# A change to a kernel

A Trainium2 kernel in raw Bass. Each change is traced through the code before it is run; then its result is given, and at the end why.

## The inputs

The reference program's inputs, by name, type and shape:

~~~text
L0_attn_x: float32 [2, 1024, 128]
L0_attn_w_dw: float32 [128, 3]
L0_attn_w_pw: float32 [128, 128]
L0_attn_w_qkv: float32 [384, 128]
L0_attn_w_o: float32 [128, 128]
L0_attn_w_gate: float32 [128, 128]
L0_attn_b_gate: float32 [128]
L0_attn_ln_g: float32 [128]
L0_attn_ln_b: float32 [128]
L0_attn_w_moe_gate: float32 [4, 128]
L0_attn_w1: float32 [4, 512, 128]
L0_attn_b1: float32 [4, 512]
L0_attn_w2: float32 [4, 128, 512]
L0_attn_b2: float32 [4, 128]
L0_ffn_wg: float32 [128, 8]
L0_ffn_w_gate: float32 [8, 128, 512]
L0_ffn_w_down: float32 [8, 512, 128]
L0_c: float32 [2, 128]
L0_wmod: float32 [128, 768]
~~~

## The kernel

This version passes the check below. Parts that the changes do not touch are left out, as marked.

~~~python
from contextlib import ExitStack
import concourse.bass as bass
from concourse import mybir
F32 = mybir.dt.float32
F32R = mybir.dt.float32r
BF16 = mybir.dt.bfloat16
U32 = mybir.dt.uint32
ALU = mybir.AluOpType
ACT = mybir.ActivationFunctionType
AX = mybir.AxisListType
P = 128
BATCH, SEQ, D = 2, 1024, 128
TOKENS = BATCH * SEQ
TILES = TOKENS // P
BT = 4
NBLK = TILES // BT
W = BT * P
TPB = SEQ // P
BPB = SEQ // W
HEADS = 16
DH = D // HEADS
# ... lines 22 to 24 left out
E1 = 4
FC = 4
E2 = 8
# ... lines 28 to 40 left out
def block_kernel(nc, x, small, proj, wmod, w1, w2, b2, w_up, w_down, const, cmask, out):
    with ExitStack() as ctx:
        def sb(name, shape, dt=F32):
            return ctx.enter_context(nc.sbuf_tensor(name, shape, dt))
        def sem(name):
            return ctx.enter_context(nc.semaphore(name))
# ... lines 47 to 49 left out
        ps = ctx.enter_context(nc.psum_tensor("ps", [P, 8, 512], F32))
        B_D, B_Q, B_KV, B_M, B_UP, B_DN = 0, 1, 2, 4, (5, 6), 7
# ... lines 52 to 63 left out
        wst = sb("wst", [P, E1, W])
        w1h, w1l = sb("w1h", [P, E1, W], F32R), sb("w1l", [P, E1, W], F32R)
        wuh, wul = sb("wuh", [P, E1, W], F32R), sb("wul", [P, E1, W], F32R)
        x_sb = sb("x_sb", [P, TILES, D])
        x2 = sb("x2", [P, TILES, D])
        h3r = sb("h3r", [P, TILES, ROW])
        h3 = h3r[:, :, 0:D]
# ... lines 71 to 73 left out
        xh = sb("xh", [P, BT, D])
        xm = sb("xm", [P, BT, D])
# ... lines 76 to 91 left out
        h2T = sb("h2T", [P, W])
        h2h, h2l = sb("h2h", [P, 2, W], F32R), sb("h2l", [P, 2, W], F32R)
        hid = sb("hid", [P, 2, FC, W])
        acc = sb("acc", [P, BT, D])
        gwT = sb("gwT", [P, P])
        gwp = sb("gwp", [P, 2, P])
        h3T = sb("h3T", [P, W])
        st = sb("st", [P, BT, 6])
# ... lines 100 to 105 stand in the diff
        scb = sb("scb", [P, 2, P])
        modT = sb("modT", [P, 2, 2])
        hbg = sb("hbg", [P, 1])
        modb = sb("modb", [P, BATCH, 4, D])
# ... lines 110 to 118 left out
        before = sb("before", [P, TILES + 1, 2 * E2], BF16)
# ... lines 120 to 130 left out
        back = wide[:, 0:TILES * 2 * D].rearrange("p (k t d) -> p k t d", t=TILES, k=2)
        def rows(e):
            return phi[:, e % 2].rearrange("p t d -> p (t d)")[:, 0:BT * ROW].rearrange("p (t d) -> p t d", t=BT)
        L = lambda n: [sem(f"{n}_{i}") for i in range(NBLK)]
# ... lines 135 to 141 stand in the diff
        modb_ready, rot0_ready, exp0_ready, phi0_ready = (
            sem(n) for n in ("modb_ready", "rot0_ready", "exp0_ready", "phi0_ready"))
        dve_step, pool_step, act_step = sem("dve_step"), sem("pool_step"), sem("act_step")
        var_ready = [sem(f"var{i}_ready") for i in range(3)]
        rstd_ready = [sem(f"rstd{i}_ready") for i in range(3)]
        xh_ready, hT_ps, hT_ready, conv0_ready, conv_ready, pw_ps, x1_ready, diff_ready = (
            sem(n) for n in ("xh_ready", "hT_ps", "hT_ready", "conv0_ready", "conv_ready", "pw_ps", "x1_ready",
                             "diff_ready"))
        qkv_ps, qkv_ready, rot_parts, rot_ready, exp_ready, phi_ready = (
            sem(n) for n in ("qkv_ps", "qkv_ready", "rot_parts", "rot_ready", "exp_ready", "phi_ready"))
        kv_ready, cum_ps, tail_ps, qT_ps, qT_ready, cum_read, tail_read, state_ready, att_ready, attT_ps, attT_ready = (
            sem(n) for n in ("kv_ready", "cum_ps", "tail_ps", "qT_ps", "qT_ready", "cum_read", "tail_read",
                             "state_ready", "att_ready", "attT_ps", "attT_ready"))
# ... lines 155 to 163 stand in the diff
                             "onehot_ready", "pos_ps", "dest_ready"))
        total_ps, count_ready, scattered = (sem(n) for n in ("total_ps", "count_ready", "scattered"))
        moved = [sem(f"moved_{e}") for e in range(E2)]
        rows_in = [sem(f"rows_in_{e}") for e in range(E2)]
        rowsT_ps, rowsT_hi, rowsT_lo, eup_ps, ehid_ready, edown_ps, eout_ready, back_i_ready = (
            sem(n) for n in ("rowsT_ps", "rowsT_hi", "rowsT_lo", "eup_ps", "ehid_ready", "edown_ps", "eout_ready",
                             "back_i_ready"))
        chosen_written = [sem(f"chosen_written_{i}") for i in range(2)]
# ... lines 172 to 184 stand in the diff
            o = pad + (blk % BPB) * W
            return ap[:, blk // BPB, o:o + W]
# ... lines 187 to 191 left out
        def up_weights(k):
            return (wuh, wul) if k // E1 == 1 else (w1h, w1l)
        def tiles(ap, blk):
            return ap[:, blk * BT:(blk + 1) * BT]
        def xstage(e):
            return (xh if e % 2 == 0 else xm)[:]
        def gelus(act, e):
            for c in range(FC):
# ... lines 200 to 203 left out
                if e < 2 and c == 0:
                    act.wait_ge(down_ps, NBLK * E1)
# ... lines 206 to 208 left out
        def _(sp):
            xv = x.rearrange("b (t p) d -> p (b t) d", p=P)
            ov = out.rearrange("b (t p) d -> p (b t) d", p=P)
            sp.dma_start(tiles(x_sb, 0), tiles(xv, 0)).then_inc(x_in[0], 16)
            sp.dma_start(s_sb[:], small).then_inc(small_in, 16)
# ... lines 214 to 222 stand in the diff
            sp.dma_start(wd_sb[:], w_down).then_inc(wd_in, 16)
            sp.wait_ge(zero_ready, 1)
            for e in range(E2):
                sp.dma_start(line2[e * LINE2:e * LINE2 + CAP, :].rearrange("(p r) d -> p (r d)", p=P),
                             zero[:, 0:BT * ROW]).then_inc(zeroed, 16)
            cz = chosen[0:2 * TOKENS, :].rearrange("(p r) d -> p (r d)", p=P)
            for i in range(BT):
                sp.dma_start(cz[:, i * 1024:(i + 1) * 1024], zero).then_inc(zeroed, 16)
            for half in range(2):
                sp.wait_ge(w_split, E1 * (half + 1))
                sp.dma_start(wst[:], w_up[:, half * E1:(half + 1) * E1, :]).then_inc(wst_in[1 + half], 16)
# ... lines 234 to 260 left out
        def _(pool):
            g = nc.gpsimd
            n = [0]
            def step(ins):
                n[0] += 1
                ins.then_inc(pool_step, 1)
                return n[0]
# ... lines 268 to 271 left out
            for par in range(2):
                for j in range(BT):
                    last = g.memset(vx[:, par, j, DH * HEADS:NH9], 1.0)
            last.then_inc(v_ones, 1)
            pool.wait_ge(pool_step, a)
# ... lines 277 to 294 stand in the diff
                if blk >= 1:
# ... lines 296 to 301 stand in the diff
                g.tensor_tensor(a, a, rot_b[:], ALU.add).then_inc(rot_ready, 1)
            def outer(t):
                blk, j = t // BT, t % BT
                wait_phi(pool, t)
                if t == 0:
                    pool.wait_ge(v_ones, 1)
                    pool.wait_ge(qkv_ready, 1)
                else:
                    pool.wait_ge(qkv_ready, BT * blk + BT)
# ... lines 311 to 314 left out
                v_ = vx[:, blk % 2, j, :].rearrange("p (m h) -> p m h", m=M1)[:, :, :, None] \
                    .broadcast_to([P, M1, HEADS, DH])
                o_ = kv[:, t % 2, :].rearrange("p (m h d) -> p m h d", m=M1, h=HEADS)
                g.tensor_tensor(o_, k_, v_, ALU.mult).then_inc(kv_ready, 1)
            def scatter(k, t):
# ... lines 320 to 326 stand in the diff
                if f == 3 and live(b + 1):
# ... lines 328 to 350 stand in the diff
                pool.wait_ge(eout_ready, e + 1)
                for j in range(BT):
# ... lines 353 to 355 left out
        def _(act):
            a_ = nc.scalar
# ... lines 358 to 363 stand in the diff
                if blk == 0:
                    act.wait_ge(mod_ready, 1)
                    act.wait_ge(pads_ready, 1)
                a_.activation(cols(hT, blk, 2), ps[:, B_D, :], ACT.Identity, bias=modT[:, 0, b:b + 1],
                              scale=modT[:, 1, b:b + 1]).then_inc(hT_ready, 1)
                act.wait_ge(hT_ready, blk + 1)
# ... lines 370 to 373 left out
            def qkv_evac(t):
# ... lines 375 to 385 left out
            def phi_exp(blk):
                act.wait_ge(rot_ready, blk + 1)
                if blk >= 1:
                    act.wait_ge(phi_ready, blk)
                a_.activation(rot_b[:], phi[:, blk % 2], ACT.Exp)
                a_.activation(qk[:], phi[:, blk % 2], ACT.Relu).then_inc(exp_ready, 1)
# ... lines 392 to 408 left out
            def x2_evac(blk):
                act.wait_ge(x2_ps, blk + 1)
                a_.activation(tiles(x2, blk), ps[:, B_D, :].rearrange("p (t d) -> p t d", t=BT), ACT.Copy) \
                    .then_inc(x2_ready, 1)
            def h2T_evac(blk):
                act.wait_ge(h2T_ps, blk + 1)
# ... lines 415 to 422 stand in the diff
            def gwT_evac(blk):
                act.wait_ge(gwT_ps, blk + 1)
                if blk >= 1:
                    act.wait_ge(b2_ps, blk)
                a_.activation(gwT[:], ps[:, B_D, 0:P], ACT.Copy).then_inc(gwT_ready, 1)
            def silu(u):
                e = u // FC
                act.wait_ge(up_ps, u + 1)
# ... lines 431 to 433 left out
                a_.activation(hid[:, e % 2, u % FC, :], ps[:, B_UP[u % 2], :], ACT.Silu,
                              bias=s_sb[:, c:c + 1]).then_inc(hid_ready, 1)
            def h3T_evac(blk):
                act.wait_ge(h3T_ps, blk + 1)
                if blk >= 1:
                    act.wait_ge(route_ps, blk)
                a_.activation(h3T[:], ps[:, B_D, :], ACT.Copy).then_inc(h3T_ready, 1)
# ... lines 441 to 447 stand in the diff
            a_.activation(rot_b[:, 0], phi[:, 0, 0], ACT.Exp)
            a_.activation(qk[:, 0], phi[:, 0, 0], ACT.Relu).then_inc(exp0_ready, 1)
            qkv_evac(2)
            qkv_evac(3)
            act.wait_ge(rot_ready, 1)
            a_.activation(rot_b[:, 1:], phi[:, 0, 1:], ACT.Exp)
            a_.activation(qk[:, 1:], phi[:, 0, 1:], ACT.Relu).then_inc(exp_ready, 1)
            for s in range(STEPS):
                b, f = divmod(s, BT)
                e = s - LAG
                def silus(c0):
                    if 0 <= e < NBLK * E1:
                        for c in range(c0, c0 + 2):
                            silu(e * FC + c)
                def query(s):
                    if s < TILES:
                        qT_evac(s)
                def attended(s):
# ... lines 466 to 471 stand in the diff
                        gwT_evac(b - 2)
                    attended(s)
                    if live(b - 1):
                        gate_evac(b - 1)
# ... lines 476 to 515 stand in the diff
                    act.wait_ge(eup_ps, FC * (e - 1))
                a_.activation(h2h[:, e % 2, :], ps[:, e % 2, :], ACT.Copy).then_inc(rowsT_hi, 1)
# ... lines 518 to 521 left out
        def _(dve):
            v = nc.vector
            n = [0]
            def step(ins):
                n[0] += 1
                ins.then_inc(dve_step, 1)
                return n[0]
            def after(k=None):
                dve.wait_ge(dve_step, n[0] if k is None else k)
            v.memset(hT[:, :, 0:2], 0.0).then_inc(pads_ready, 1)
            statistics = []
            def stats(i, blk, src):
                if statistics:
                    dve.wait_ge(*statistics[-1])
                statistics.append((var_ready[i], blk + 1))
                for j in range(BT):
                    step(v.bn_stats(st[:, j, :], src[:, j, :]))
                after()
# ... lines 540 to 552 stand in the diff
                v.tensor_scalar(hbg[:], s_sb[:, S_BG:S_BG + 1], 0.5, None, ALU.mult)
                dve.wait_ge(mod_ps, 1)
                v.tensor_copy(modT[:, 0, :], ps[:, B_D, 0:2])
                v.tensor_scalar(modT[:, 1, :], ps[:, B_D, 2:4], 1.0, None, ALU.add).then_inc(mod_ready, 1)
            def modulation_rows():
                dve.wait_ge(mod_ps, 2)
                for b in range(BATCH):
                    last = v.tensor_copy(modb[:, b].rearrange("p m d -> p (m d)"), ps[:, B_UP[b], :])
                last.then_inc(modb_ready, 1)
            def residual_scales():
                dve.wait_ge(modb_ready, 1)
                v.tensor_scalar(modb[:, :, 2, :], modb[:, :, 2, :], 1.0, None, ALU.add)
                for m in (0, 3):
# ... lines 566 to 574 left out
                    step(v.tensor_scalar(t0, t0, -1.0, None, ALU.add))
                    after()
                    step(v.tensor_tensor(s, t0, t1, ALU.mult))
                    after()
# ... lines 579 to 588 stand in the diff
                step(v.scalar_tensor_tensor(conv[:], h[:, 1:1 + W], s_sb[:, S_DW + 1:S_DW + 2], conv[:],
                                            ALU.mult, ALU.add))
                after()
                v.scalar_tensor_tensor(conv[:], h[:, 2:2 + W], s_sb[:, S_DW + 2:S_DW + 3], conv[:],
                                       ALU.mult, ALU.add).then_inc(conv_ready, 1)
            def residual1(blk):
                dve.wait_ge(pw_ps, blk + 1)
                ins = v.tensor_tensor(cols(x1T, blk, 1), ps[:, B_D, :], cols(hT, blk, 2), ALU.add)
                if blk % BPB == 0:
                    step(ins)
                    after()
                    ins = v.tensor_copy(x1T[:, blk // BPB, 0:1], x1T[:, blk // BPB, 1:2])
                ins.then_inc(x1_ready, 1)
            def rotate(blk):
                dve.wait_ge(qkv_ready, BT * blk + BT)
                dve.wait_ge(phi_ready, blk)
                if blk >= 2:
                    dve.wait_ge(tail_ps, BT * (blk - 1))
                    dve.wait_ge(kv_ready, BT * (blk - 1))
                rotated(blk, 0, BT).then_inc(rot_parts, 1)
            def rotated(blk, j0, j1):
                nj = j1 - j0
                i = (blk % BPB * BT + j0) * DH
                cs, sn = (c_sb[:, c + i:c + i + nj * DH].rearrange("p (t e) -> p t e", t=nj)[:, :, None, :]
                          .broadcast_to([P, nj, 2 * HEADS, DH]) for c in (C_COS, C_SIN))
                q4 = qk[:, j0:j1].rearrange("p t (h e) -> p t h e", e=DH)
                v.tensor_tensor(phi[:, blk % 2, j0:j1].rearrange("p t (h e) -> p t h e", e=DH), q4, cs, ALU.mult)
                pair = lambda ap: ap.rearrange("p t h (f two) -> p t h f two", two=2)
                return v.tensor_tensor(pair(rot_b[:, j0:j1].rearrange("p t (h e) -> p t h e", e=DH)),
                                       pair(q4)[:, :, :, :, ::-1], pair(sn), ALU.mult)
            def first_features():
                dve.wait_ge(qkv_ready, 1)
# ... lines 621 to 631 stand in the diff
                dve.wait_ge(exp_ready, 1)
                v.scalar_tensor_tensor(phi[:, 0, 1:], rot_b[:, 1:], 1.0, qk[:, 1:], ALU.min, ALU.add) \
                    .then_inc(phi_ready, 1)
            def feature(blk):
                dve.wait_ge(exp_ready, blk + 1)
                v.scalar_tensor_tensor(phi[:, blk % 2], rot_b[:], 1.0, qk[:], ALU.min, ALU.add).then_inc(phi_ready, 1)
            def attend(t):
# ... lines 639 to 657 left out
                if first:
                    r, ins = 0, v.tensor_copy(rden[:, 1, 0:1], nd[:, 0, 0:1])
                else:
                    r, ins = 1, v.tensor_tensor(nd[:, 1, :], ps[:, B_M, D:D + NH9], nd[:, 0, :], ALU.add)
# ... lines 662 to 672 left out
            def state_add(t):
# ... lines 674 to 676 left out
                v.tensor_tensor(state[:], gtmp[:, 0, 0:2].rearrange("p a d -> p (a d)")[:, 0:NH9], state[:],
                                ALU.add).then_inc(state_ready, 1)
            def residual2(blk):
# ... lines 680 to 682 left out
                step(v.scalar_tensor_tensor(x2T[:], gate[:], 1.0, ps[:, B_D, :], ALU.add, ALU.mult))
                after()
                v.scalar_tensor_tensor(x2T[:], x2T[:], 0.5, cols(x1T, blk, 1), ALU.mult, ALU.add) \
                    .then_inc(x2T_ready, 1)
# ... lines 687 to 703 stand in the diff
                lp = ps[:, B_D, 0:BT * E1].rearrange("p (t e) -> p t e", t=BT)
                step(v.tensor_reduce(sm_r[:, 0, :], lp, AX.X, ALU.max))
                after()
                v.tensor_tensor(sm[:], lp, sm_r[:, 0, :, None].broadcast_to([P, BT, E1]), ALU.subtract) \
                    .then_inc(mix_shift, 1)
            def mix_b(blk):
                dve.wait_ge(mix_exp, blk + 1)
# ... lines 711 to 715 left out
                    dve.wait_ge(v_ones, 1)
                v.tensor_tensor(gwp[:, blk % 2, 0:BT * E1].rearrange("p (t e) -> p t e", t=BT), sm[:],
# ... lines 718 to 723 stand in the diff
            def add_expert(e):
                dve.wait_ge(down_ps, e + 1)
                for j in range(BT):
                    c = j * E1 + e % E1
                    last = v.scalar_tensor_tensor(acc[:, j, :], ps[:, mix_bank(e), j * D:(j + 1) * D], gwp[:, e // E1 % 2, c:c + 1],
                                                  acc[:, j, :], ALU.mult, ALU.add)
                last.then_inc(down_added, 1)
                dve.wait_ge(down_added, e + 1)
            def residual3(blk):
                b = blk // BPB
                step(v.tensor_tensor(acc[:], acc[:], modb[:, b, 0, None, :].broadcast_to([P, BT, D]), ALU.mult))
                after()
                step(v.tensor_tensor(tiles(x_sb, blk), acc[:], tiles(x_sb, blk), ALU.add))
                after()
            def norm3(blk):
# ... lines 739 to 745 left out
                for j in range(BT):
                    t = BT * blk + j
                    last = v.scalar_tensor_tensor(h3[:, t, :], h3[:, t, :], rstd[2][:, t:t + 1], modb[:, b, 1, :],
# ... lines 749 to 752 left out
            def route_a(blk):
                dve.wait_ge(route_ps, blk + 1)
                step(v.tensor_copy(lg[:], ps[:, B_D, 0:BT * E2].rearrange("p (t e) -> p t e", t=BT)))
                after()
                step(v.tensor_reduce(rs[:, 0, :], lg[:], AX.X, ALU.max))
                after()
                v.tensor_tensor(gt_[:], lg[:], bc(rs[:, 0, :]), ALU.subtract).then_inc(route_shift, 1)
# ... lines 760 to 841 left out
            def row_addresses(e):
# ... lines 843 to 849 left out
                step(v.tensor_tensor(row_w[:, e, :], addr[:, 2, :], w_first, ALU.add))
                after()
                v.tensor_copy(back_i[:, e, :], addr[:, 3, :]).then_inc(back_i_ready, 1)
                dve.wait_ge(back_i_ready, e + 1)
# ... lines 854 to 860 stand in the diff
            for s in range(STEPS):
# ... lines 862 to 919 stand in the diff
                if e >= 2:
                    dve.wait_ge(eup_ps, FC * (e - 1))
                v.tensor_tensor(h2l[:, e % 2, :], ps[:, e % 2, :], h2h[:, e % 2, :].bitcast(F32), ALU.subtract) \
# ... lines 923 to 926 left out
            for e in range(E2):
# ... lines 928 to 933 left out
                for j in range(BT):
                    last = v.tensor_scalar(xstage(e)[:, j, :], ps[:, 6 + e % 2, j * D:(j + 1) * D],
# ... lines 936 to 946 left out
        def _(pe):
            m = nc.tensor
            freed = {}
            def claim(bank, reader, count):
                if bank in freed:
                    pe.wait_ge(*freed[bank])
                freed[bank] = (reader, count)
            def mm(o, l, r, start=True, stop=True):
                return m.matmul(o, l, r, start=start, stop=stop)
            def modulation():
# ... lines 957 to 959 left out
                for i in range(2):
                    last = mm(ps[:, B_D, 2 * i:2 * i + 2], wmod_sb[:, i * D:(i + 1) * D], scT[:])
                last.then_inc(mod_ps, 1)
            def modulation_rows():
                pe.wait_ge(scb_ready, 1)
                for b in range(BATCH):
                    last = mm(ps[:, B_UP[b], :], scb[:, b, :], wmod_sb[:, 2 * D:6 * D])
                last.then_inc(mod_ps, 1)
                freed[B_UP[0]] = freed[B_UP[1]] = (modb_ready, 1)
            def transposes(bank, src, src_ready, count, done, reader):
                pe.wait_ge(src_ready, count)
                claim(bank, reader, count)
                for j in range(BT):
                    last = m.transpose(ps[:, bank, j * P:(j + 1) * P], src[:, j], ident)
                last.then_inc(done, 1)
            def pointwise(blk):
                pe.wait_ge(conv_ready, blk + 1)
                if blk == 0:
                    pe.wait_ge(proj_in, 16)
                claim(B_D, x1_ready, blk + 1)
                mm(ps[:, B_D, :], proj_sb[:, 0:P], conv[:]).then_inc(pw_ps, 1)
            def qkv(t):
                blk = t // BT
                pe.wait_ge(x1_ready, blk + 1)
                bank = qkv_bank(t)
                claim(bank, qkv_ready, t + 1)
                o = 1 + (t % TPB) * P
                mm(ps[:, bank, 0:3 * D], x1T[:, blk // BPB, o:o + P], proj_sb[:, P:4 * P]).then_inc(qkv_ps, 1)
            def q_transpose(t):
                wait_phi(pe, t)
                claim(B_Q, qT_ready, t + 1)
                m.transpose(ps[:, B_Q, 384:512], phi[:, t // BT % 2, t % BT, 0:D], ident).then_inc(qT_ps, 1)
            def prefix(t):
                blk, j = t // BT, t % BT
# ... lines 994 to 999 stand in the diff
                if t % TPB != TPB - 1:
                    mm(ps[:, B_M, 2 * D + 16:2 * D + 16 + NH9], phi[:, blk % 2, j, D:2 * D], vx[:, blk % 2, j, :])
# ... lines 1002 to 1005 left out
                mm(ps[:, B_M, 0:D], tri, kv_[:, 1024:CH]).then_inc(tail_ps, 1)
# ... lines 1007 to 1017 left out
            def x2_transposes(blk):
                pe.wait_ge(x2T_ready, blk + 1)
                claim(B_D, x2_ready, blk + 1)
                for j in range(BT):
                    last = m.transpose(ps[:, B_D, j * P:(j + 1) * P], x2T[:, j * P:(j + 1) * P], ident)
                last.then_inc(x2_ps, 1)
            def mix_logits(blk):
                pe.wait_ge(h2T_ready, blk + 1)
                claim(B_D, mix_shift, blk + 1)
                for j in range(BT):
                    last = mm(ps[:, B_D, j * E1:(j + 1) * E1], h2T[:, j * P:(j + 1) * P], s_sb[:, S_MG:S_MG + E1])
# ... lines 1029 to 1063 left out
            def route_logits(blk):
                pe.wait_ge(h3T_ready, blk + 1)
                claim(B_D, route_shift, blk + 1)
                for j in range(BT):
                    last = mm(ps[:, B_D, j * E2:(j + 1) * E2], h3T[:, j * P:(j + 1) * P], s_sb[:, S_WG:S_WG + E2])
                last.then_inc(route_ps, 1)
            def positions(blk):
                pe.wait_ge(onehot_ready, blk + 1)
                claim(B_D, dest_ready, blk + 1)
                for j in range(BT):
                    t = BT * blk + j
                    o = ps[:, B_D, j * 2 * E2:(j + 1) * 2 * E2]
                    mm(o, strict, ohb[:, t, :], stop=False)
                    last = mm(o, ones, before[:, t, :], start=False)
                last.then_inc(pos_ps, 1)
# ... lines 1079 to 1085 left out
            for s in range(STEPS):
                b, f = divmod(s, BT)
                e = s - LAG
                def ups(c0):
                    if 0 <= e < NBLK * E1:
                        for c in range(c0, c0 + 2):
                            up(e * FC + c)
                def downs(ahead=0):
                    k = e - 1 + ahead
                    if 0 <= k < NBLK * E1:
                        bank = mix_bank(k)
                        claim(bank, down_added, k + 1)
                        down(bank, w2_sb[:, k % E1], hid[:, k % 2], down_ps, hid_ready, k * FC)
                def attention(order):
                    for part in order:
                        if part == "q" and s < TILES:
                            q_transpose(s)
                        if part == "a" and 1 <= s <= TILES:
                            att_transpose(s - 1)
# ... lines 1105 to 1110 stand in the diff
                        mix_weights_transpose(b - 2)
                    downs()
                    attention("pa")
                    if live(b - 1):
                        out_and_gate(b - 1)
                    ups(2)
                    if live(b - 2):
                        mix_bias(b - 2)
# ... lines 1119 to 1168 stand in the diff
                pe.wait_ge(rows_in[e], 16)
                claim(e % 2, rowsT_lo, e + 1)
                for j in range(BT):
                    last = m.transpose(ps[:, e % 2, j * P:(j + 1) * P], rows(e)[:, j, 0:D], ident)
                last.then_inc(rowsT_ps, 1)
            def expert_up(e):
                pe.wait_ge(rowsT_lo, e + 1)
                pe.wait_ge(w_split, E1 + e + 1)
# ... lines 1177 to 1240 left out
~~~

## The check

Each version is built for the chip and then run in the instruction-level simulator with its race detector on. The run must end, and the outputs must be finite and agree with the reference within bounds. A version can fail by a data race, a semaphore race, a deadlock, NaN or inf, wrong values, a read of memory that it has not written, or a refusal by the build. The simulator fills memory that was never written with NaN and refuses most reads of bytes that still belong to an earlier tile.

## Change 1, to the kernel above

~~~diff
--- before.py
+++ after.py
@@ -100,6 +100,7 @@
         mv = [sb(f"mv{i}", [P, TILES, 2]) for i in range(3)]
         ve = [sb(f"ve{i}", [P, TILES]) for i in range(3)]
         rstd = [sb(f"rstd{i}", [P, TILES]) for i in range(3)]
+        shift = [sb(f"shift{i}", [P, TILES]) for i in range(2)]
         mhalf = sb("mhalf", [P, BT])
         zero = wuh[:, 0:2, :].bitcast(F32).rearrange("p e f -> p (e f)")
         scT = sb("scT", [P, 2])
@@ -135,7 +136,7 @@
         x_in = L("x_in")
         small_in, mod_in, proj_in, w2_in, wd_in = (sem(n) for n in ("small_in", "mod_in", "proj_in", "w2_in", "wd_in"))
         wst_in = [sem(f"wst_in_{i}") for i in range(3)]
-        w_split = sem("w_split")
+        w_high, w_split = sem("w_high"), sem("w_split")
         zero_ready, zeroed = sem("zero_ready"), sem("zeroed")
         sc_ready, scb_ready, mod_ps, mod_ready = (sem(n) for n in ("sc_ready", "scb_ready", "mod_ps", "mod_ready"))
         pads_ready, v_ones = sem("pads_ready"), sem("v_ones")
@@ -155,9 +156,9 @@
         og_ps, gate_ready, x2T_ready, x2_ps, x2_ready, xm_ready, h2T_ps, h2T_ready, h2_split = (
             sem(n) for n in ("og_ps", "gate_ready", "x2T_ready", "x2_ps", "x2_ready", "xm_ready", "h2T_ps",
                              "h2T_ready", "h2_split"))
-        mix_ps, mix_shift, mix_exp, mix_ready, gwT_ps, gwT_ready, b2_ps, acc_ready = (
+        mix_ps, mix_shift, mix_exp, mix_ready, gwT_ps, gwT_ready, b2_ps, acc_ready, x3_ready, h2_high = (
             sem(n) for n in ("mix_ps", "mix_shift", "mix_exp", "mix_ready", "gwT_ps", "gwT_ready", "b2_ps",
-                             "acc_ready"))
+                             "acc_ready", "x3_ready", "h2_high"))
         up_ps, hid_ready, down_ps, down_added = (sem(n) for n in ("up_ps", "hid_ready", "down_ps", "down_added"))
         h3_ready, h3T_ps, h3T_ready, route_ps, route_shift, route_exp, onehot_ready, pos_ps, dest_ready = (
             sem(n) for n in ("h3_ready", "h3T_ps", "h3T_ready", "route_ps", "route_shift", "route_exp",
@@ -172,13 +173,13 @@
         back_in = L("back_in")
         comb_ready, stored = sem("comb_ready"), sem("stored")
         LAG = BT + 3
-        STEPS = (NBLK + 3) * BT
-        STEPS_MIX = NBLK * E1 + LAG - 1
+        STEPS = NBLK * E1 + LAG
+        LAST = NBLK - 1
         def live(blk):
             return 0 <= blk < NBLK
         def qkv_bank(t):
             blk, j = divmod(t, BT)
-            return ((B_Q, B_KV, B_KV + 1, B_M), (B_Q, B_UP[0], B_UP[1], B_Q))[blk][j] if blk < 2 else B_Q
+            return ((B_Q, B_KV, B_KV + 1, B_M), (B_Q, B_UP[0], B_UP[1], B_Q))[min(blk, 1)][j] if blk < 3 else B_Q
         def mix_bank(e):
             return B_KV if e == NBLK * E1 - 1 else B_DN
         def cols(ap, blk, pad):
@@ -214,9 +215,10 @@
             sp.dma_start(c_sb[:], const).then_inc(small_in, 16)
             sp.dma_start(cm_sb[:], cmask).then_inc(small_in, 16)
             sp.dma_start(wmod_sb[:], wmod).then_inc(mod_in, 16)
+            sp.dma_start(tiles(x_sb, 1), tiles(xv, 1)).then_inc(x_in[1], 16)
             sp.dma_start(proj_sb[:], proj).then_inc(proj_in, 16)
             sp.dma_start(wst[:], w1).then_inc(wst_in[0], 16)
-            for b in range(1, NBLK):
+            for b in range(2, NBLK):
                 sp.dma_start(tiles(x_sb, b), tiles(xv, b)).then_inc(x_in[b], 16)
             sp.dma_start(w2_sb[:], w2).then_inc(w2_in, 16)
             sp.dma_start(b2_sb[:], b2).then_inc(w2_in, 16)
@@ -277,18 +279,19 @@
             def inv_std(i, blk):
                 pool.wait_ge(var_ready[i], blk + 1)
                 a = step(g.tensor_scalar(tiles(ve[i], blk), tiles(mv[i], blk)[:, :, 1], LN_EPS, None, ALU.add))
+                if i < 2:
+                    a = step(g.tensor_scalar(tiles(shift[i], blk), tiles(mv[i], blk)[:, :, 0], -1.0, None, ALU.mult))
                 pool.wait_ge(pool_step, a)
-                g.tensor_tensor(tiles(rstd[i], blk), tiles(ve[i], blk), mhalf[:], ALU.pow) \
+                ins = g.tensor_tensor(tiles(rstd[i], blk), tiles(ve[i], blk), mhalf[:], ALU.pow)
+                if i == 2:
+                    ins.then_inc(rstd_ready[i], 1)
+                    return
+                pool.wait_ge(pool_step, step(ins))
+                g.tensor_tensor(tiles(shift[i], blk), tiles(shift[i], blk), tiles(rstd[i], blk), ALU.mult) \
                     .then_inc(rstd_ready[i], 1)
             def split(k):
                 hi, lo = (w[:, k % E1, :] for w in up_weights(k))
-                pool.wait_ge(wst_in[k // E1], 16)
-                if k == E1:
-                    pool.wait_ge(zeroed, 16 * (E2 + BT))
-                if k == 2 * E1:
-                    pool.wait_ge(up_ps, NBLK * E1 * FC)
-                a = step(g.tensor_copy(hi, wst[:, k % E1, :]))
-                pool.wait_ge(pool_step, a)
+                pool.wait_ge(w_high, k + 1)
                 g.tensor_tensor(lo, wst[:, k % E1, :], hi.bitcast(F32), ALU.subtract).then_inc(w_split, 1)
             def difference(blk):
                 pool.wait_ge(x1_ready, blk + 1)
@@ -296,6 +299,11 @@
                     pool.wait_ge(og_ps, blk)
                 g.tensor_tensor(diff[:], cols(x1T, blk, 1), cols(x1T, blk, 0), ALU.subtract) \
                     .then_inc(diff_ready, 1)
+            def residual3(blk):
+                pool.wait_ge(down_added, (blk + 1) * E1)
+                ga = modb[:, blk // BPB, 0, None, :].broadcast_to([P, BT, D])
+                pool.wait_ge(pool_step, step(g.tensor_tensor(acc[:], acc[:], ga, ALU.mult)))
+                g.tensor_tensor(tiles(x_sb, blk), acc[:], tiles(x_sb, blk), ALU.add).then_inc(x3_ready, 1)
             def rotate_sum(blk):
                 pool.wait_ge(rot_parts, blk)
                 a = phi[:, blk % 2]
@@ -320,7 +328,13 @@
                 g.indirect_dma_start(out=(line1, line2)[k],
                                      out_offset=bass.IndirectOffsetOnAxis(dest_i[:, t, k:k + 1], 0),
                                      in_=h3r[:, t, :], in_offset=None).then_inc(scattered, 16)
+            def scatters(blk):
+                pool.wait_ge(dest_ready, blk + 1)
+                for j in range(BT):
+                    for k in range(2):
+                        scatter(k, BT * blk + j)
             inv_std(0, 0)
+            inv_std(0, 1)
             outer(0)
             for s in range(STEPS):
                 b, f = divmod(s, BT)
@@ -328,23 +342,23 @@
                     rotate_sum(b + 1)
                 if s + 1 < TILES:
                     outer(s + 1)
-                if f == 0 and live(b + 1):
-                    inv_std(0, b + 1)
-                if f == 0 and live(b - 3) and b - 3 < NBLK - 1:
+                if f == 0 and live(b - 3):
+                    residual3(b - 3)
+                if f == 1 and live(b - 3):
                     inv_std(2, b - 3)
-                if s == STEPS_MIX + 1:
-                    inv_std(2, NBLK - 1)
                 if s < 2 * E1:
                     split(s)
-                if f == 1 and live(b - 1):
+                if f == 2 and live(b - 1):
                     inv_std(1, b - 1)
+                if f == 2 and live(b + 2):
+                    inv_std(0, b + 2)
                 if f == 3 and live(b):
                     difference(b)
-                if f == 3 and live(b - 3):
-                    pool.wait_ge(dest_ready, b - 2)
-                    for j in range(BT):
-                        for k in range(2):
-                            scatter(k, BT * (b - 3) + j)
+                if f == 2 and live(b - 4):
+                    scatters(b - 4)
+            inv_std(2, LAST)
+            scatters(LAST - 1)
+            scatters(LAST)
             for e in range(E1):
                 split(2 * E1 + e)
             for e in range(E2):
@@ -358,6 +372,28 @@
             n = [0]
             act.wait_ge(small_in, 48)
             a_.activation(scT[:], s_sb[:, S_C:S_C + 2], ACT.Silu).then_inc(sc_ready, 1)
+            def normalise(i, blk, src, dst, done):
+                act.wait_ge(rstd_ready[i], blk + 1)
+                for j in range(BT):
+                    t = BT * blk + j
+                    last = a_.activation(dst[:, j, :], src[:, t, :], ACT.Identity, bias=shift[i][:, t:t + 1],
+                                         scale=rstd[i][:, t:t + 1])
+                last.then_inc(done, 1)
+            def high_part(k):
+                act.wait_ge(wst_in[k // E1], 16)
+                if k == E1:
+                    act.wait_ge(zeroed, 16 * (E2 + BT))
+                if k == 2 * E1:
+                    act.wait_ge(up_ps, NBLK * E1 * FC)
+                a_.activation(up_weights(k)[0][:, k % E1, :], wst[:, k % E1, :], ACT.Copy).then_inc(w_high, 1)
+            def xhat(blk):
+                if blk >= 1:
+                    act.wait_ge(hT_ps, blk)
+                normalise(0, blk, x_sb, xh, xh_ready)
+            def xhat2(blk):
+                if blk >= 1:
+                    act.wait_ge(h2T_ps, blk)
+                normalise(1, blk, x2, xm, xm_ready)
             def hT_evac(blk):
                 b = blk // BPB
                 act.wait_ge(hT_ps, blk + 1)
@@ -415,8 +451,12 @@
                 if blk >= 1:
                     act.wait_ge(h2_split, blk)
                     act.wait_ge(mix_ps, blk)
+                if blk >= 2:
+                    act.wait_ge(up_ps, (blk - 1) * E1 * FC)
                 a_.activation(h2T[:], ps[:, B_D, :], ACT.Identity, bias=s_sb[:, S_LB:S_LB + 1],
                               scale=s_sb[:, S_LG:S_LG + 1]).then_inc(h2T_ready, 1)
+                act.wait_ge(h2T_ready, blk + 1)
+                a_.activation(h2h[:, blk % 2, :], h2T[:], ACT.Copy).then_inc(h2_high, 1)
             def mix_exps(blk):
                 act.wait_ge(mix_shift, blk + 1)
                 a_.activation(sm[:], sm[:], ACT.Exp).then_inc(mix_exp, 1)
@@ -441,7 +481,10 @@
             def route_exps(blk):
                 act.wait_ge(route_shift, blk + 1)
                 a_.activation(gt_[:], gt_[:], ACT.Exp).then_inc(route_exp, 1)
+            xhat(0)
             hT_evac(0)
+            xhat(1)
+            a_.preload_act_table(ACT.Exp)
             qkv_evac(0)
             qkv_evac(1)
             act.wait_ge(rot0_ready, 1)
@@ -466,6 +509,8 @@
                     if 1 <= s <= TILES:
                         attT_evac(s - 1)
                 if f == 0:
+                    if live(b + 1):
+                        hT_evac(b + 1)
                     silus(0)
                     query(s)
                     if live(b - 2):
@@ -476,40 +521,49 @@
                     silus(2)
                 if f == 1:
                     silus(0)
+                    query(s)
+                    if live(b - 1):
+                        x2_evac(b - 1)
                     if live(b + 1):
-                        hT_evac(b + 1)
-                    query(s)
-                    if live(b - 1):
-                        x2_evac(b - 1)
+                        qkv_evac(BT * (b + 1))
                     silus(2)
-                    if live(b - 3):
-                        h3T_evac(b - 3)
+                    if live(b + 1):
+                        qkv_evac(BT * (b + 1) + 1)
+                        qkv_evac(BT * (b + 1) + 2)
                     attended(s)
                 if f == 2:
                     query(s)
+                    if live(b - 1):
+                        xhat2(b - 1)
+                    if live(b + 1):
+                        qkv_evac(BT * (b + 1) + 3)
                     silus(0)
-                    if live(b + 1):
-                        qkv_evac(BT * (b + 1))
-                        qkv_evac(BT * (b + 1) + 1)
+                    if live(b - 3):
+                        h3T_evac(b - 3)
                     if live(b - 1):
                         h2T_evac(b - 1)
                     silus(2)
-                    if live(b + 1):
-                        qkv_evac(BT * (b + 1) + 2)
                     attended(s)
-                    if live(b + 1):
-                        qkv_evac(BT * (b + 1) + 3)
+                if f == 3:
+                    query(s)
+                    silus(0)
                     if live(b - 3):
                         route_exps(b - 3)
-                if f == 3:
-                    query(s)
+                    if live(b + 1):
+                        phi_exp(b + 1)
                     if live(b - 1):
                         mix_exps(b - 1)
-                    silus(0)
                     silus(2)
                     attended(s)
-                    if live(b + 1):
-                        phi_exp(b + 1)
+                    if live(b + 2):
+                        xhat(b + 2)
+                if s < 2 * E1:
+                    high_part(s)
+            route_exps(LAST - 1)
+            h3T_evac(LAST)
+            route_exps(LAST)
+            for e in range(E1):
+                high_part(2 * E1 + e)
             for e in range(E2):
                 act.wait_ge(rowsT_ps, e + 1)
                 if e >= 2:
@@ -540,13 +594,6 @@
                 for j in range(BT):
                     last = v.bn_aggr(tiles(mv[i], blk)[:, j, :], st[:, j, :])
                 last.then_inc(var_ready[i], 1)
-            def normalise(i, blk, src, dst, done):
-                dve.wait_ge(rstd_ready[i], blk + 1)
-                for j in range(BT):
-                    t = BT * blk + j
-                    last = v.tensor_scalar(dst[:, j, :], src[:, j, :], mv[i][:, t, 0:1], rstd[i][:, t:t + 1],
-                                           ALU.subtract, ALU.mult)
-                last.then_inc(done, 1)
             def modulation():
                 dve.wait_ge(sc_ready, 1)
                 v.tensor_copy(scb[:], scT[:, :, None].broadcast_to([P, 2, P])).then_inc(scb_ready, 1)
@@ -579,10 +626,6 @@
             def ln1(blk):
                 dve.wait_ge(x_in[blk], 16)
                 stats(0, blk, tiles(x_sb, blk))
-            def xhat(blk):
-                if blk >= 1:
-                    dve.wait_ge(hT_ps, blk)
-                normalise(0, blk, tiles(x_sb, blk), xh, xh_ready)
             def conv_taps(blk):
                 dve.wait_ge(conv0_ready, blk + 1)
                 h = hT[:, blk // BPB, (blk % BPB) * W:(blk % BPB) * W + W + 2]
@@ -621,11 +664,11 @@
                 step(rotated(0, 0, 1))
                 after()
                 v.tensor_tensor(phi[:, 0, 0], phi[:, 0, 0], rot_b[:, 0], ALU.add).then_inc(rot0_ready, 1)
-                dve.wait_ge(qkv_ready, BT)
-                step(rotated(0, 1, BT))
                 dve.wait_ge(exp0_ready, 1)
                 v.scalar_tensor_tensor(phi[:, 0, 0], rot_b[:, 0], 1.0, qk[:, 0], ALU.min, ALU.add) \
                     .then_inc(phi0_ready, 1)
+                dve.wait_ge(qkv_ready, BT)
+                step(rotated(0, 1, BT))
                 after()
                 v.tensor_tensor(phi[:, 0, 1:], phi[:, 0, 1:], rot_b[:, 1:], ALU.add).then_inc(rot_ready, 1)
                 modulation_rows()
@@ -687,17 +730,11 @@
             def ln2(blk):
                 dve.wait_ge(x2_ready, blk + 1)
                 stats(1, blk, tiles(x2, blk))
-            def xhat2(blk):
-                if blk >= 1:
-                    dve.wait_ge(h2T_ps, blk)
-                normalise(1, blk, tiles(x2, blk), xm, xm_ready)
             def split2(blk):
-                dve.wait_ge(h2T_ready, blk + 1)
+                dve.wait_ge(h2_high, blk + 1)
                 if blk >= 2:
                     dve.wait_ge(up_ps, (blk - 1) * E1 * FC)
                 i = blk % 2
-                step(v.tensor_copy(h2h[:, i, :], h2T[:]))
-                after()
                 v.tensor_tensor(h2l[:, i, :], h2T[:], h2h[:, i, :].bitcast(F32), ALU.subtract).then_inc(h2_split, 1)
             def mix_a(blk):
                 dve.wait_ge(mix_ps, blk + 1)
@@ -718,6 +755,8 @@
                                 sm_r[:, 1, :, None].broadcast_to([P, BT, E1]), ALU.mult).then_inc(mix_ready, 1)
             def acc_start(blk):
                 dve.wait_ge(b2_ps, blk + 1)
+                if blk >= 1:
+                    dve.wait_ge(x3_ready, blk)
                 v.tensor_tensor(acc[:], ps[:, B_Q, :].rearrange("p (t d) -> p t d", t=BT), tiles(x2, blk),
                                 ALU.add).then_inc(acc_ready, 1)
                 dve.wait_ge(acc_ready, blk + 1)
@@ -854,7 +893,7 @@
             ln1(0)
             dve.wait_ge(small_in, 48)
             modulation()
-            xhat(0)
+            ln1(1)
             conv_taps(0)
             residual1(0)
             first_features()
@@ -862,58 +901,61 @@
                 b, f = divmod(s, BT)
                 if f == 1 and live(b - 2):
                     acc_start(b - 2)
-                if f == 3 and live(b - 1):
-                    mix_a(b - 1)
-                if 0 <= s - LAG - 2 < NBLK * E1 - 1:
+                if 0 <= s - LAG - 2:
                     add_expert(s - LAG - 2)
-                if s == STEPS_MIX + 1:
-                    add_expert(s - LAG - 1)
-                    residual3(NBLK - 1)
-                    stats(2, NBLK - 1, tiles(x_sb, NBLK - 1))
-                if s == BT:
-                    residual_scales()
-                if f == 0:
-                    if live(b - 3) and b - 3 < NBLK - 1:
-                        residual3(b - 3)
-                        stats(2, b - 3, tiles(x_sb, b - 3))
-                    if live(b + 1):
-                        ln1(b + 1)
-                if f == 1:
-                    if live(b - 3):
-                        norm3(b - 3)
-                    if live(b + 1):
-                        conv_taps(b + 1)
-                if f == 2:
+                if f == 0 and live(b + 1):
+                    conv_taps(b + 1)
+                if f == 1 and live(b + 1):
+                    residual1(b + 1)
+                if f == 2 and b < 2:
+                    rotate(b + 1)
+                if f == 2 and live(b - 4):
+                    route_c(b - 4)
+                if f == 3:
                     if live(b - 3):
                         route_a(b - 3)
                     if live(b - 1):
-                        xhat2(b - 1)
-                if f == 3 and live(b + 1):
-                    rotate(b + 1)
+                        mix_a(b - 1)
                 if s < TILES:
                     attend(s)
                 if f == 0:
                     if live(b - 1):
                         residual2(b - 1)
-                    if live(b + 1):
-                        xhat(b + 1)
+                    if live(b - 3):
+                        dve.wait_ge(x3_ready, b - 2)
+                        stats(2, b - 3, tiles(x_sb, b - 3))
                 if f == 1:
-                    if live(b + 1):
-                        residual1(b + 1)
                     if live(b - 1):
                         ln2(b - 1)
+                    if live(b + 2):
+                        ln1(b + 2)
+                    if live(b - 3):
+                        norm3(b - 3)
                 if f == 2:
+                    if b >= 2 and live(b + 1):
+                        rotate(b + 1)
                     if live(b - 1):
                         split2(b - 1)
-                    if live(b - 3):
-                        route_b(b - 3)
                 if f == 3:
                     if live(b + 1):
                         feature(b + 1)
+                    if b == 0:
+                        residual_scales()
                     if live(b - 1):
                         mix_b(b - 1)
                     if live(b - 3):
-                        route_c(b - 3)
+                        route_b(b - 3)
+            route_a(LAST - 1)
+            route_b(LAST - 1)
+            add_expert(NBLK * E1 - 2)
+            add_expert(NBLK * E1 - 1)
+            residual3(LAST)
+            stats(2, LAST, tiles(x_sb, LAST))
+            route_c(LAST - 1)
+            norm3(LAST)
+            route_a(LAST)
+            route_b(LAST)
+            route_c(LAST)
             counts()
             def low_part(e):
                 dve.wait_ge(rowsT_hi, e + 1)
@@ -994,6 +1036,7 @@
                 kv_ = kv[:, t % 2, :]
                 pe.wait_ge(kv_ready, t + 1)
                 claim(B_KV, cum_read, t + 1)
+                claim(B_KV + 1, cum_read, t + 1)
                 mm(ps[:, B_KV, :], tri, kv_[:, 0:512])
                 mm(ps[:, B_KV + 1, :], tri, kv_[:, 512:1024]).then_inc(cum_ps, 1)
                 claim(B_M, tail_read, t + 1)
@@ -1105,6 +1148,8 @@
                         if part == "p" and s < TILES:
                             prefix(s)
                 if f == 0:
+                    if live(b + 1):
+                        transposes(B_D, xh, xh_ready, b + 2, hT_ps, hT_ready)
                     ups(0)
                     attention("q")
                     if live(b - 2):
@@ -1119,50 +1164,50 @@
                 if f == 1:
                     ups(0)
                     if live(b + 1):
-                        transposes(B_D, xh, xh_ready, b + 2, hT_ps, hT_ready)
+                        pointwise(b + 1)
                     attention("qp")
                     if live(b - 1):
                         x2_transposes(b - 1)
+                    if live(b + 1):
+                        qkv(BT * (b + 1))
                     ups(2)
+                    if live(b + 1):
+                        qkv(BT * (b + 1) + 1)
+                    downs()
+                    if live(b + 1):
+                        qkv(BT * (b + 1) + 2)
+                    if live(b - 4):
+                        positions(b - 4)
+                    attention("a")
+                if f == 2:
+                    attention("q")
+                    if live(b + 1):
+                        qkv(BT * (b + 1) + 3)
+                    ups(0)
                     if live(b - 3):
                         transposes(B_D, tiles(h3, b - 3), h3_ready, b - 2, h3T_ps, h3T_ready)
+                    attention("p")
+                    if live(b - 1):
+                        transposes(B_D, xm, xm_ready, b, h2T_ps, h2T_ready)
+                    ups(2)
                     downs()
-                    attention("a")
-                    if live(b + 1):
-                        pointwise(b + 1)
-                if f == 2:
-                    attention("q")
                     if live(b - 3):
                         route_logits(b - 3)
-                    ups(0)
-                    if live(b + 1):
-                        qkv(BT * (b + 1))
-                    attention("p")
-                    if live(b + 1):
-                        qkv(BT * (b + 1) + 1)
-                    if live(b - 1):
-                        transposes(B_D, xm, xm_ready, b, h2T_ps, h2T_ready)
-                    ups(2)
-                    if live(b + 1):
-                        qkv(BT * (b + 1) + 2)
-                    downs()
-                    if s == STEPS_MIX:
-                        downs(1)
                     attention("a")
-                    if live(b + 1):
-                        qkv(BT * (b + 1) + 3)
                 if f == 3:
                     attention("q")
                     if live(b - 1):
                         mix_logits(b - 1)
                     ups(0)
                     attention("p")
+                    downs()
                     ups(2)
-                    if s < STEPS_MIX:
-                        downs()
-                    if live(b - 3):
-                        positions(b - 3)
                     attention("a")
+            downs(1)
+            positions(LAST - 1)
+            transposes(B_D, tiles(h3, LAST), h3_ready, NBLK, h3T_ps, h3T_ready)
+            route_logits(LAST)
+            positions(LAST)
             claim(B_D, count_ready, 1)
             mm(ps[:, B_D, 0:2 * E2], ones, before[:, TILES, :]).then_inc(total_ps, 1)
             def rows_transpose(e):
~~~

### Trace

1. Hunks in order.
- Buffers: `shift` (2 × [P, TILES]) is added.
- Semaphores: `w_high`, `x3_ready`, `h2_high` are added.
- Constants: STEPS becomes NBLK*E1+LAG = 16+7 = 23, and LAST = 3. `qkv_bank` lets block 2 reuse block 1's banks.
- SP: x block 1 is loaded earlier.
- Pool: `inv_std` also forms `shift`. `split` loses the high copy and waits on `w_high`. It gains `residual3` and `scatters`, and the loop is reordered.
- ACT: gains `normalise`, `high_part`, `xhat`, `xhat2` and the h2h copy, and its loop is reordered.
- DVE: loses normalise and the high copies, `acc_start` waits on `x3_ready`, and the loop is reordered with a tail.
- PE: an extra claim on B_KV+1, a reordered loop and a tail.

2. `shift` arithmetic. Pool does `step(ve)`, then `step(shift = -mean)`, and waits on `pool_step` for the second. It computes rstd, waits again with `pool.wait_ge(pool_step, step(ins))`, and only then multiplies shift by rstd with the increment of `rstd_ready[i]`. ACT computes rstd*x + shift = (x - mean)*rstd. The value is right, and [P,1] scale and bias operands are legal for ACTIVATE per the Trainium skill's ScalarE page. Space grows by 2 × 64 bytes per partition, which is small.

3. Can block 2's qkv in B_UP meet the expert ups? `qkv(9)` and `qkv(10)` come at PE step 5. The first `ups` is at s = 7 (e = 0). `claim(bank, qkv_ready, t + 1)` records their reader. For block 1, `freed[B_UP[...]] = (modb_ready, 1)` guards entry. The claims inside `up` are left out, but the printed chain up to step 6 is ordered.

4. Expert indices. With s ending at 22, e = 15 is the last ups, and downs cover k = 0..14. `downs(1)` after the loop gives k = 15-1+1 = 15. DVE adds experts 0..13 in the loop (s = 9..22), then 14 and 15. The counts agree.

5. Accumulator handoff. Does Pool's `residual3(0)` at s = 12 race with `acc_start(1)` at s = 13? Pool waits `down_added >= 4`, which add_expert(3) gives at DVE s = 12. DVE waits `x3_ready >= 1` in `acc_start(1)` and before `stats(2, 0, ...)`. Middle trip: s = 16 handles block 1, and `acc_start(2)` at s = 17 waits for 2. Last trip: s = 20 handles block 2, and `acc_start(3)` at s = 21 waits for 3. Block 3 stays on DVE. Each access is separated by one of those two waits.

6. Weight split, data side. ACT writes hi from wst after `wst_in`, and Pool writes lo after `pool.wait_ge(w_high, k + 1)`. SP reloads wst only after `w_split`, which follows both reads. The zero alias in wuh is guarded by `act.wait_ge(zeroed, 16 * (E2 + BT))`. So the data is ordered, and there remains the question of progress: Pool's step s now cannot pass `split(s)` until ACT has issued `high_part(s)`.

7. Where does each stand in its step? On ACT, `if s < 2 * E1: high_part(s)` is the last statement of step s, after all four f blocks. On Pool, `if s < 2 * E1: split(s)` precedes both `if f == 2 and live(b - 1): inv_std(1, b - 1)` and `if f == 2 and live(b + 2): inv_std(0, b + 2)`. ACT waits for `rstd_ready` in `normalise`. The steps with s < 8 are therefore run by hand.

8. s = 0 and 1: ACT has no xhat in the f = 0 or f = 1 blocks, so it reaches high_part(0) and high_part(1), and Pool passes. s = 2: b = 0, so live(b-1) is false and there is no xhat2. ACT reaches high_part(2), w_high = 3, Pool's split(2) passes, and inv_std(0, 2) follows. s = 3: ACT's xhat(2) needs `rstd_ready[0] >= 3`, issued by Pool at s = 2 after split(2), so it is satisfied. high_part(3) then lets split(3) pass. s = 4 and 5: ACT does hT_evac, x2_evac and qkv evacuations, none of which wait on a Pool product behind split(4) or split(5). After s = 5, w_high = 6.

9. s = 6: b = 1, f = 2.
- ACT runs query(6), then `if live(b - 1): xhat2(b - 1)`, which is xhat2(0). It has no h2T_ps wait for block 0. `normalise(1, 0, ...)` executes `act.wait_ge(rstd_ready[1], 1)`.
- `rstd_ready[1]` is incremented only at the end of `inv_std(1, blk)`. Its first call is Pool's inv_std(1, 0) at this same s = 6.
- Pool at s = 6 does outer(7) and then split(6), whose first instruction is `pool.wait_ge(w_high, 7)`.
- w_high is 6. The seventh increment is high_part(6), behind xhat2(0) in ACT's stream.

The cycle is ACT xhat2(0) → Pool inv_std(1, 0) → Pool split(6) → ACT high_part(6) → ACT xhat2(0).

10. Could anything break it? The prologues call inv_std only as (0, 0) and (0, 1), and ACT's prologue has no high_part. The ACT loop is fully visible across the kernel text and the diff, with no further high_part before step 6. Each queue issues its waits in program order, and no other engine increments `w_high` or `rstd_ready[1]`. The cycle does not depend on timing.

11. The remaining places, briefly. h2T_evac(2) at s = 14 waits `up_ps >= 16`, reached at s = 10. Positions, route_c and scatters for blocks 0 and 1 fall at s = 17/18 and 21/22. In the tail, route_a(2) precedes positions(2), and route_c(2) precedes the transposes of h3 block 3. No second cycle shows there. `a_.preload_act_table(ACT.Exp)` is a builder call on which the Trainium skill does not say anything, and it touches no named buffer.

12. Weighing. Up to step 6 the printed lines show no race or value fault. At step 6, ACT and Pool block each other on every schedule, and PE and DVE then starve because xm, h2T and later kv tiles never arrive. The forecast is a deadlock between `xhat2(0)` on ACT and `split(6)` on Pool.

Verdict before the run: it deadlocks (chance of passing: 3 in 100).

### Result

The version deadlocked.

~~~text
DeadlockException: Deadlock detected!
simulate(): machine quiescent with 25 timeline(s) still parked — deadlock:
  core 0 I-1529: parked on SemWait { wait: SyncWait { sync_type: semaphore, id: 144, ant_name: Some("qkv_ready"), wait_mode: sem_ge_imm, wait_value: Some(12), wait_reg: None }, receive_overhead_ns: 11 }
  core 0 I-2702: parked on SemWait { wait: SyncWait { sync_type: semaphore, id: 165, ant_name: Some("xm_ready"), wait_mode: sem_ge_imm, wait_value: Some(1), wait_reg: None }, receive_overhead_ns: 12 }
  core 0 I-341: parked on SemWait { wait: SyncWait { sync_type: semaphore, id: 112, ant_name: Some("w_high"), wait_mode: sem_ge_imm, wait_value: Some(7), wait_reg: None }, receive_overhead_ns: 35 }
  core 0 I-797: parked on SemWait { wait: SyncWait { sync_type: semaphore, id: 133, ant_name: Some("rstd1_ready"), wait_mode: sem_ge_imm, wait_value: Some(1), wait_reg: None }, receive_overhead_ns: 8 }
[cut]
~~~

## Trying a fix

Step 9 found it: in the message `w_high` parked at 7 is Pool's `split(6)`, and `rstd1_ready` at 1 is ACT's `xhat2(0)`. `xm_ready` at 1 and `qkv_ready` at 12 starve behind ACT. Pool must issue `inv_std(1, 0)` before it waits for `high_part(6)`.

~~~diff
--- before.py
+++ after.py
@@ -347,10 +347,10 @@
                 if f == 1 and live(b - 3):
                     inv_std(2, b - 3)
-                if s < 2 * E1:
-                    split(s)
                 if f == 2 and live(b - 1):
                     inv_std(1, b - 1)
                 if f == 2 and live(b + 2):
                     inv_std(0, b + 2)
+                if s < 2 * E1:
+                    split(s)
                 if f == 3 and live(b):
                     difference(b)
~~~

`inv_std(1, 0)` needs only `ln2(0)` of DVE step 5, so `xhat2(0)` runs, ACT reaches `high_part(6)` and `split(6)` follows. `inv_std(0, 3)` needs `ln1(3)`, also of step 5. The reload of wst still waits for four splits, and no count or buffer changes. The remaining risk is a fault of the later reordered steps or the tail that the deadlock hid; the printed order there shows none. Chance of passing: 77 in 100.

The patched version passed the check.

The pass confirms that the patch cures the cycle and that the later steps and the tail, which the deadlock had hidden, hold in the simulator; the patched version was not run on a chip. It adds no wait and only moves `split(2)` behind `inv_std(0, 2)`, and `split(6)` behind `inv_std(1, 0)` and `inv_std(0, 3)`. "The reload of wst still waits for four splits" is true of the first reload; the second waits for eight, `E1 * (half + 1)`. No other printed place needs mending.

## Why change 1 failed

The deciding rule comes from the code: each engine meets its waits in its own order, and here each of two engines held back the increment that the other waited for. Before change 1 `split` made its own high part on Pool, and DVE did the normalising, so neither wait of the cycle stood where it does now. A chip would hang too: the Trainium skill's page on debugging hangs lists unsatisfiable semaphore waits as a cause.

The trace in hindsight. The verdict before the run was right. Step 9 decided it, with steps 7 and 8 supplying the order and the count of 6.

One detail of step 12 is inexact as to DVE: "PE and DVE then starve because xm, h2T and later kv tiles never arrive". PE does stop on `xm_ready`, but the wait for `qkv_ready` 12 fits DVE's `rotate(2)`: 4·2 + 4 = 12, missing because `qkv_evac(11)` is behind `xhat2(0)`.

Step 3 leaned on the left-out body of `up`, and step 8 on left-out evacuation bodies. The pass of the patched version leaves no further deadlock showing, as step 11 expected, and meets no trouble from `preload_act_table`.

To carry over. When work is divided between two engines inside a shared step loop, write both engines' statements of one step in order, and check that neither waits for the other's later statement while holding back what the other needs first. Begin with the steps where a conditional block becomes live, here s = 6, and go on through the others.
